# A change to a kernel

A Trainium2 kernel in raw Bass. Each change is traced through the code before it is run; then its result is given, and at the end why.

## The inputs

From the reference program:

~~~python
kernel_name = 'mk_prb_d1_jaxref_r8_866db7'
~~~

The reference program's inputs, by name, type and shape:

~~~text
L0_attn_x: float32 [8, 512, 128]
L0_attn_w_qkv: float32 [128, 3072]
L0_attn_w_out: float32 [1024, 128]
L0_attn_b_out: float32 [128]
L0_attn_logit_scale: float32 [16, 1, 1]
L0_ffn_Wqkv: float32 [6, 128, 3072]
L0_ffn_q_scale: float32 [6, 64]
L0_ffn_k_scale: float32 [6, 64]
L0_ffn_Wo: float32 [6, 1024, 128]
L0_ffn_ln_g: float32 [6, 128]
L0_ffn_ln_b: float32 [6, 128]
L0_ffn_W1: float32 [6, 128, 682]
L0_ffn_b1: float32 [6, 682]
L0_ffn_W2: float32 [6, 341, 128]
L0_ffn_b2: float32 [6, 128]
~~~

## The kernel

This version passes the check below. Parts that the changes do not touch are left out, as marked.

~~~python
from contextlib import ExitStack
import numpy as np
import concourse.bass as bass
from concourse import mybir
P = 128
ALU = mybir.AluOpType
ACT = mybir.ActivationFunctionType
F32 = mybir.dt.float32
I32 = mybir.dt.int32
BF16 = mybir.dt.bfloat16
X = mybir.AxisListType.X
DIM = 128
H, DH = 16, 64
PAIRS = H // 2
INNER = H * DH
WIN = 32
KEYS = 2 * WIN
SEQ = 512
NU = SEQ // P
NW = P // WIN
QK_SCALE = 8.0
MAX_LOG_SCALE = float(np.log(1.0 / 0.01))
NORM_FLOOR = 1e-24
EPS = 1e-5
FH = int(DIM * 4 * 2 / 3)
CH = [P, P, FH - 2 * P]
NC = len(CH)
ONES_ROW = 96
NEG = -1e30
RS = 11
RS_POOL = 12
TILES = H * NU
def build(nc, x_in, consts, a_logit, a_bout, a_wqk, a_wv, a_wo, l_wqk, l_wv, l_wo, l_scale, l_w1, l_w2, l_small, out):
    NB = x_in.shape[0]
    L = l_w1.shape[0]
    NBLK = NB * NU
    x_dram = x_in.rearrange("b (k p) d -> p (b k) d", p=P)
    out_dram = out.rearrange("b (k p) d -> b p k d", p=P)
    with ExitStack() as ctx:
        def sb(name, shape, dt=F32):
            return ctx.enter_context(nc.sbuf_tensor(name, shape, dt))
        credits = {}
        def sem(name, credit=0):
            s = ctx.enter_context(nc.semaphore(name))
            credits[name] = (s, credit)
            return s
        def at(name, n):
            return n + credits[name][1]
# ... lines 49 to 67 left out
        mh = sb("mh", [P, H, DIM])
# ... lines 69 to 89 left out
        ass = sb("ass", [P, 2, 2 * H])
        arn = sb("arn", [P, 2, 2 * H])
# ... lines 92 to 106 left out
        qTA = kflat[:, 0:PAIRS * SEQ].rearrange("p (h c) -> p h c", h=PAIRS)
        kTA = kflat[:, PAIRS * SEQ:2 * PAIRS * SEQ].rearrange("p (h c) -> p h c", h=PAIRS)
        pTA = t12[:].rearrange("p (s k q) -> p s k q", s=2, k=NU)
        eA = es[:].rearrange("p (s k) -> p s k", s=2)
        yA = y[:].rearrange("p h c -> p (h c)")
        xnb = pn[:, 0:SEQ]
        qkA, sqA = (qk[:], t1), (sq[:], t2)
        qnA = (qn[:], xw[:].rearrange("p u w d -> p (u w d)"))
# ... lines 115 to 122 left out
        ps = ctx.enter_context(nc.psum_tensor("ps", [P, 8 * 512], F32))
        def bank(n, w=1):
            return ps[:, 512 * n:512 * (n + w)]
        pool0, pool1, pool2, pool3 = bank(0, 2), bank(2, 2), bank(4, 2), bank(6, 2)
        ps_out, ps_x = bank(6), bank(7)
# ... lines 128 to 152 left out
        a_sq = sem("a_sq")
        a_ss = sem("a_ss")
        a_fl = sem("a_fl")
        a_gs = sem("a_gs")
        a_rs = sem("a_rs")
        a_dev = sem("a_dev")
        a_qn = sem("a_qn", 2)
        a_t = sem("a_t", 3)
# ... lines 161 to 168 left out
        a_ptsb = sem("a_ptsb")
        a_y = sem("a_y")
        a_ysb = sem("a_ysb")
# ... lines 172 to 229 left out
        def keys(odd, u):
            rows = slice(odd * DH, (odd + 1) * DH)
            return (kpad[rows].rearrange("p (a s) c -> p a s c", s=2)[:, :, odd, WIN + u * P:WIN + (u + 1) * P],
                    pool1[rows].rearrange("p (h c) -> p h c", h=PAIRS))
        def layer_blocks(eng, l, turn):
            g0 = l * NBLK
            for c in (-3, -2, -1):
                turn(g0, 0, c, False)
            if NB > 1:
                with eng.Fori(0, NB - 1) as b:
                    for c in range(NU):
                        turn(g0 + b * NU, b * NU, c, False)
            for c in range(NU):
                turn(g0 + (NB - 1) * NU, (NB - 1) * NU, c, True)
        def stages(c, last):
            return [c + k >= 0 and (not last or c + k < NU) for k in range(4)]
        def slot(h):
            return h % 2 * PAIRS + h // 2
        def heads(ap, n):
            return ap.rearrange("p (h d) -> p h d", h=n)
        def newton(pool, done, count, root, half, tmp):
            for step in range(RS_POOL):
                to, a, b, op = ((tmp, root, root, ALU.mult), (tmp, tmp, half, ALU.mult),
                                (tmp, c15[:], tmp, ALU.subtract), (root, root, tmp, ALU.mult))[step % 4]
                if step:
                    pool.wait_ge(done, count * RS_POOL + step)
                nc.gpsimd.tensor_tensor(to, a, b, op).then_inc(done, 1)
        def rsqrt(src, dst, tmp, calls, pre, const):
            steps = [0]
            def link(ins):
                steps[0] += 1
                ins.then_inc(s_rs, 1)
                if steps[0] < RS:
                    nc.vector.wait_ge(s_rs, calls * RS + steps[0])
# ... lines 264 to 272 left out
        def _(sp):
# ... lines 274 to 280 left out
            for b in range(NB):
                sp.dma_start(acc[:, b * SEQ:(b + 1) * SEQ].rearrange("p (k d) -> p k d", k=NU),
                             x_dram[:, b * NU:(b + 1) * NU, :]).then_inc(s_ld, 16)
            def attention_weights(wqk_dram, wv_dram, wo_dram):
                sp.dma_start(wqk[:], wqk_dram).then_inc(s_wa, 16)
                sp.dma_start(wv[:].rearrange("p h d -> p (h d)"), wv_dram).then_inc(s_wa, 16)
                sp.dma_start(wo[:].rearrange("p h d -> p (h d)"), wo_dram).then_inc(s_wa, 16)
            def layer_row(ap, l):
                return ap[bass.ds(l, 1)].rearrange("a p n -> (a p) n")
            def layer_attention_weights(l):
                attention_weights(layer_row(l_wqk, l), layer_row(l_wv, l), layer_row(l_wo, l))
            def ffn_weights(l):
                sp.dma_start(w1[:], layer_row(l_w1, l)).then_inc(s_wf, 16)
                sp.dma_start(w2[:].rearrange("p c d -> p (c d)"), layer_row(l_w2, l)).then_inc(s_wf, 16)
                sp.dma_start(sm[:], layer_row(l_small, l)).then_inc(s_wf, 16)
                sp.dma_start(qks[:].rearrange("p a d -> p (a d)"),
                             l_scale[bass.ds(l, 1)].rearrange("a n -> (a n)").partition_broadcast(P)).then_inc(s_wqs, 16)
# ... lines 298 to 308 left out
            with sp.Fori(0, NB) as b:
                sp.wait_ge(s_fin, b + 1)
                sp.dma_start(out_dram[bass.ds(b, 1)].rearrange("b p k d -> p (b k) d"),
                             x[:, bass.ds(b * SEQ, SEQ)].rearrange("p (k d) -> p k d", k=NU)).then_inc(s_out, 16)
            sp.wait_ge(s_out, 16 * NB)
        @block.gpsimd
        def _(pool):
            nc.gpsimd.memset(onesd[:], 1.0 / DIM).then_inc(s_avg, 1)
            nc.gpsimd.memset(c15[:], 1.5).then_inc(s_avg, 1)
            pool.wait_ge(s_avg, 2)
            with pool.Fori(0, NB) as b:
                pool.wait_ge(a_xn, b + 1)
                nc.gpsimd.tensor_copy(x[:, bass.ds(b * SEQ, SEQ)], xnb).then_inc(a_xcp, 1)
                for u in range(NU):
                    g = b * NU + u
                    pool.wait_ge(a_gs, g + 1)
                    newton(pool, a_rs, g, arn[:, u % 2], ass[:, u % 2], art[:, u % 2])
            pool.wait_ge(a_acc, at("a_acc", NB))
            nc.gpsimd.memset(xsT[:], 0.0).then_inc(s_zero, 1)
            nc.gpsimd.memset(kpad[:], 0.0).then_inc(s_zero, 1)
            def turn(g, lb, c, last):
                has = stages(c, last)
                if has[2]:
                    n = c + 2
                    for i in range(2):
                        half = slice(i * INNER, (i + 1) * INNER)
                        pool.wait_ge(l_rp, at("l_rp", (g + n) * 2 + (i + 1)))
                        rotated = nc.gpsimd.tensor_tensor(t1[:, half], t1[:, half], t2[:, half], ALU.add)
                    rotated.then_inc(l_rot, 1)
                    pool.wait_ge(l_rot, g + (n + 1))
                    pool.wait_ge(l_gs, g + (n + 1))
                    newton(pool, l_rs, g + n, rn[:], ss[:], rt[:])
                if has[1]:
                    n = c + 1
                    pool.wait_ge(l_rd, g + (n + 1))
                    pool.wait_ge(l_pt, at("l_pt", g + n))
                    nc.gpsimd.tensor_tensor(heads(pn[:], H), heads(es[:], H),
                                            rden[:].unsqueeze(2).to_broadcast([P, H, KEYS]), ALU.mult).then_inc(l_p, 1)
            with pool.Fori(0, L) as l:
                layer_blocks(pool, l, turn)
        @block.scalar
        def _(act):
            act.wait_ge(s_ld, 16 * (4 + NB))
            act.activation(identb[:], ident, ACT.Copy).then_inc(s_mask, 1)
            for m in range(2):
                act.activation(mask[:, m], cst[:, P + m * KEYS:P + (m + 1) * KEYS].unsqueeze(1)
                               .to_broadcast([P, H // 2, KEYS]), ACT.Copy).then_inc(s_mask, 1)
            act.wait_ge(s_sc, 1)
            act.activation(sc[:], sc[:], ACT.Exp).then_inc(s_sc, 1)
            act.wait_ge(s_sc, 2)
            with act.Fori(0, NB) as b:
                act.wait_ge(a_xt, b + 1)
                act.activation(xnT, ps_x, ACT.Copy).then_inc(a_xtsb, 1)
                for u in range(NU + 1):
                    if u < NU:
                        g = b * NU + u
                        act.wait_ge(a_qn, at("a_qn", g - 1))
                        for i in range(2):
                            act.wait_ge(a_pj, g * 2 + (i + 1))
                            act.activation(qkA[u % 2][:, i * INNER:(i + 1) * INNER], (pool0, pool1)[i], ACT.Copy).then_inc(a_qk, 1)
                        act.wait_ge(a_qk, at("a_qk", g * 2 + 2))
                        act.activation(sqA[u % 2], qkA[u % 2], ACT.Square).then_inc(a_sq, 1)
                    if u >= 1:
                        g = b * NU + (u - 1)
                        for i in range(2):
                            act.wait_ge(a_t, at("a_t", g * 2 + (i + 1)))
                            act.activation((qTA, kTA)[i][:, :, (u - 1) * P:u * P],
                                           (pool2, pool3)[i].rearrange("p (h c) -> p h c", h=PAIRS),
                                           ACT.Copy).then_inc(a_tsb, 1)
                for n in range(TILES + 2):
                    if n < TILES:
                        h = n // NU
                        act.wait_ge(a_nm, b * TILES + (n + 1))
                        if n >= 2:
                            act.wait_ge(a_pt, b * TILES + (n - 1))
                        act.activation(eA[:, n % 2], bank(sbank[n % 3]), ACT.Exp, bias=anm[:, n % 4:n % 4 + 1],
                                       scale=sc[:, h:h + 1], accum_out=aden[:, n % 4:n % 4 + 1]).then_inc(a_e, 1)
                    if 1 <= n <= TILES:
                        m = n - 1
                        h, qb = m // NU, m % NU
                        act.wait_ge(a_pt, b * TILES + (m + 1))
                        if h >= 2 and qb == 0:
                            act.wait_ge(a_y, b * H + (h - 1))
                        act.activation(pTA[:, h % 2, :, qb * P:(qb + 1) * P],
                                       bank(2 + m % 2).rearrange("p (k q) -> p k q", k=NU), ACT.Copy).then_inc(a_ptsb, 1)
                    if n >= NU + 1 and (n - 1) % NU == 0:
                        h = (n - 1) // NU - 1
                        act.wait_ge(a_y, b * H + (h + 1))
                        act.activation(yA[:, (h % 2) * SEQ:(h % 2 + 1) * SEQ], bank(4 + h % 2), ACT.Copy).then_inc(a_ysb, 1)
            def windows(u):
                a = xsT[:, u * P:u * P + KEYS]
                return bass.AP(a.tensor, a.offset, [list(a.ap[0]), [WIN, NW], [1, KEYS]])
            def copy_y(count, odd, done_y, copied, src):
                act.wait_ge(done_y, count)
                act.activation(y[:].rearrange("p (a s) (w q) -> p s w a q", s=2, w=NW)[:, odd],
                               src.rearrange("p (w a q) -> p w a q", w=NW, a=PAIRS), ACT.Copy).then_inc(copied, 1)
            def turn(g, lb, c, last):
                has = stages(c, last)
                if has[3]:
                    n = c + 3
                    act.wait_ge(l_xt, at("l_xt", g + (n - 1)))
                    act.activation(xin[:, n % 2], x[:, bass.ds((lb + n) * DIM, DIM)], ACT.Copy).then_inc(l_xin, 1)
                if has[2]:
                    n = c + 2
                    act.wait_ge(l_rp, at("l_rp", (g + n) * 2))
                    act.wait_ge(l_sq, at("l_sq", g + n))
                    act.wait_ge(l_pq, g + (n + 1))
                    act.activation(qk[:, 0:INNER], pool0, ACT.Copy).then_inc(l_q, 1)
                if has[2]:
                    n = c + 2
                    act.wait_ge(l_q, g + (n + 1))
                    act.wait_ge(l_ss, at("l_ss", g + n))
                    act.activation(sq[:, 0:INNER], qk[:, 0:INNER], ACT.Square)
                if has[2]:
                    n = c + 2
                    act.wait_ge(l_pk, g + (n + 1))
                    act.activation(qk[:, INNER:2 * INNER], pool1, ACT.Copy).then_inc(l_k, 1)
# ... lines 426 to 434 left out
                if has[0]:
                    n = c
                    act.wait_ge(l_pt, at("l_pt", g + (n + 1)))
                    act.activation(pT[:].rearrange("p h c -> p (h c)"), pool2, ACT.Copy).then_inc(l_pT, 1)
                if has[2]:
                    n = c + 2
# ... lines 441 to 446 left out
                if has[0]:
                    copy_y(g + (c + 1), 0, l_y0, l_y0sb, pool2)
                if has[3]:
                    n = c + 3
                    u = n % NU
                    act.wait_ge(l_xt, at("l_xt", g + (n + 1)))
                    act.activation(xsT[0:DH, WIN + u * P:WIN + (u + 1) * P], ps_x[0:DH, 0:P], ACT.Copy)
                    act.activation(xsT[DH:P, WIN + 1 + u * P:WIN + 1 + (u + 1) * P], ps_x[DH:P, 0:P],
                                   ACT.Copy).then_inc(l_xsT, 1)
                    act.wait_ge(l_xsT, g + (n + 1))
# ... lines 457 to 465 left out
            def ffn_in(n, b):
                act.wait_ge(f_xt, at("f_xt", n))
                act.activation(fin, x[:, bass.ds(b * SEQ, SEQ)], ACT.Copy).then_inc(f_in, 1)
            def ffn_copy(n):
                act.wait_ge(f_xt, at("f_xt", n + 1))
                act.activation(fT[0:DH, :], bank(0)[0:DH, :], ACT.Copy)
                act.activation(fT[DH:P, 1:SEQ], bank(0)[DH:P, 0:SEQ - 1], ACT.Copy).then_inc(f_T, 1)
            def ffn_square(n):
                act.wait_ge(f_d, n + 1)
                act.activation(fsq, fd, ACT.Square).then_inc(f_sq, 1)
            def ffn_gelu(n, c):
                act.wait_ge(f_u, at("f_u", n * NC + (c + 1)))
                act.wait_ge(f_h, at("f_h", n * NC + (c - 1)))
                act.activation(fg[0:CH[c], c % 2], bank((5, 7, 5)[c])[0:CH[c], :], ACT.Gelu,
                               bias=b1s[0:CH[c], NC + c:NC + c + 1]).then_inc(f_g, 1)
            act.wait_ge(s_zero, 2)
            act.wait_ge(a_xcp, at("a_xcp", NB))
            with act.Fori(0, L) as l:
# ... lines 484 to 487 left out
                act.wait_ge(f_xt, at("f_xt", l * NB + 1))
                act.activation(fT[DH:P, 0:1], xsT[DH:P, 0:1], ACT.Copy)
                ffn_copy(l * NB)
                if NB > 1:
# ... lines 492 to 494 left out
                def ffn_turn(n, b, more, further):
                    if more:
                        ffn_copy(n + 1)
                    ffn_gelu(n, 0)
                    if more:
                        ffn_square(n + 1)
                    ffn_gelu(n, 1)
                    if further:
                        ffn_in(n + 2, b + 2)
                    ffn_gelu(n, 2)
                if NB > 2:
                    with act.Fori(0, NB - 2) as b:
                        ffn_turn(l * NB + b, b, True, True)
                if NB > 1:
                    ffn_turn(l * NB + (NB - 2), NB - 2, True, False)
                ffn_turn(l * NB + (NB - 1), NB - 1, False, False)
        @block.vector
        def _(dve):
            def fold(n):
                dve.wait_ge(s_m, n + 1)
                nc.vector.tensor_copy(mh[:].rearrange("p h d -> p (h d)"), bank(2, 4)).then_inc(s_msb, 1)
            dve.wait_ge(s_ld, 16 * (4 + NB))
            nc.vector.tensor_scalar(sc[:], sc[:], MAX_LOG_SCALE, None, ALU.min).then_inc(s_sc, 1)
            nc.vector.memset(fh[DH:P, NC - 1], 0.0).then_inc(s_row, 1)
            dve.wait_ge(s_row, 1)
            nc.vector.memset(fh[ONES_ROW:ONES_ROW + 1, NC - 1], 1.0).then_inc(s_row, 1)
            fold(0)
            dve.wait_ge(s_sc, 2)
            with dve.Fori(0, NB) as b:
                for u in range(NU):
                    if u == 0:
                        dve.wait_ge(a_mv, at("a_mv", b))
                    stat = nc.vector.bn_stats(st[:, u], acc[:, bass.ds(b * SEQ + u * P, P)])
                stat.then_inc(a_st, 1)
                dve.wait_ge(a_st, b + 1)
                nc.vector.memset(rt[:, 0:NU], 0.0)
                for u in range(NU):
                    stat = nc.vector.bn_aggr(mv[:, bass.ds(b * NU + u, 1)].rearrange("p a s -> p (a s)"), st[:, u])
                stat.then_inc(a_mv, 1)
            dve.wait_ge(a_mv, at("a_mv", NB))
            rsqrt((mv[:, :, 1], av[:]), rstd[:], artmp[:], 0, ALU.add, EPS)
            dve.wait_ge(s_rs, RS)
            with dve.Fori(0, NB) as b:
                tokens = acc[:, bass.ds(b * SEQ, SEQ)]
                dve.wait_ge(a_xcp, at("a_xcp", b))
                nc.vector.tensor_tensor(heads(xnb, NU), heads(tokens, NU),
                                        mv[:, bass.ds(b * NU, NU), 0:1].to_broadcast([P, NU, DIM]), ALU.subtract).then_inc(a_dev, 1)
                dve.wait_ge(a_dev, b + 1)
                nc.vector.tensor_tensor(heads(xnb, NU), heads(xnb, NU),
                                        rstd[:, bass.ds(b * NU, NU)].unsqueeze(2).to_broadcast([P, NU, DIM]),
                                        ALU.mult).then_inc(a_xn, 1)
                for u in range(NU + 1):
                    if u < NU:
                        g = b * NU + u
                        half = ass[:, u % 2]
                        dve.wait_ge(a_sq, g + 1)
                        nc.vector.tensor_reduce(half, heads(sqA[u % 2], 2 * H), X, ALU.add).then_inc(a_ss, 1)
                        dve.wait_ge(a_ss, g + 1)
                        nc.vector.tensor_scalar(half, half, NORM_FLOOR, 0.5, ALU.max, ALU.mult).then_inc(a_fl, 1)
                        dve.wait_ge(a_fl, g + 1)
                        nc.vector.tensor_scalar(arn[:, u % 2].bitcast(I32), half.bitcast(I32), -0.5,
                                                float(0x5F3759DF - (1 << 22)), ALU.mult, ALU.add).then_inc(a_gs, 1)
                    if u >= 1:
                        g, v = b * NU + (u - 1), (u - 1) % 2
                        dve.wait_ge(a_rs, (g + 1) * RS_POOL)
                        dve.wait_ge(a_t, at("a_t", (g - 1) * 2))
                        nc.vector.tensor_tensor(heads(qnA[v], 2 * H), heads(qkA[v], 2 * H),
                                                arn[:, v].unsqueeze(2).to_broadcast([P, 2 * H, DH]), ALU.mult).then_inc(a_qn, 1)
                for n in range(TILES + 1):
                    if n < TILES:
                        h, i = n // NU, n % 4
                        dve.wait_ge(a_s, b * TILES + (n + 1))
                        nc.vector.tensor_reduce(amx[:, i:i + 1], bank(sbank[n % 3]), X, ALU.max).then_inc(a_mx, 1)
                        dve.wait_ge(a_mx, b * TILES + (n + 1))
                        nc.vector.tensor_scalar(anm[:, i:i + 1], amx[:, i:i + 1], sc[:, h:h + 1], -1.0,
                                                ALU.mult, ALU.mult).then_inc(a_nm, 1)
                    if n >= 1:
                        m, i = n - 1, (n - 1) % 4
                        dve.wait_ge(a_e, b * TILES + (m + 1))
                        nc.vector.reciprocal(ardn[:, i:i + 1], aden[:, i:i + 1]).then_inc(a_rd, 1)
                        dve.wait_ge(a_rd, b * TILES + (m + 1))
                        nc.vector.tensor_scalar(eA[:, m % 2], eA[:, m % 2], ardn[:, i:i + 1], None, ALU.mult).then_inc(a_p, 1)
                tokens_b = tokens.rearrange("p (k d) -> p k d", k=NU)
                nc.vector.tensor_tensor(tokens_b, tokens_b, boutb[:].unsqueeze(1).to_broadcast([P, NU, DIM]),
                                        ALU.add).then_inc(a_b, 1)
                dve.wait_ge(a_b, b + 1)
                dve.wait_ge(a_o, b + 1)
                nc.vector.tensor_tensor(tokens, tokens, ps_out, ALU.add).then_inc(a_acc, 1)
            FIRST = 1
            def scale_tables(l):
                dve.wait_ge(s_wqs, (l + 1) * 16)
                nc.vector.tensor_tensor(tabl[:, 0].rearrange("p b c d -> p b (c d)"), tab[:, 0].rearrange("p b c d -> p b (c d)"),
                                        qks[:].rearrange("p c d -> p (c d)").unsqueeze(1).to_broadcast([P, NU, 2 * DH]),
                                        ALU.mult)
                for lo, hi in ((0, DH // 2), (DH // 2, 0)):
                    t = nc.vector.tensor_tensor(tabl[:, 1, :, :, lo:lo + DH // 2], tab[:, 1, :, :, lo:lo + DH // 2],
                                                qks[:, :, hi:hi + DH // 2].unsqueeze(1).to_broadcast([P, NU, 2, DH // 2]),
                                                ALU.mult)
                t.then_inc(s_tab, 1)
                dve.wait_ge(s_tab, l + 1)
            def turn(g, lb, c, last):
                has = stages(c, last)
                def odd_keys(n):
                    dve.wait_ge(l_tk, at("l_tk", g + (n + 1)))
                    nc.vector.tensor_copy(*keys(1, n % NU)).then_inc(l_kT2, 1)
                if has[1] and not has[2]:
                    odd_keys(c + 1)
                if has[2]:
                    n = c + 2
                    u = n % NU
                    for i, copied in enumerate((l_q, l_k)):
                        if i == 1 and has[1]:
                            odd_keys(c + 1)
                        half = slice(i * INNER, (i + 1) * INNER)
                        q3, t13, t23 = (heads(a[:, half], H) for a in (qk, t1, t2))
                        dve.wait_ge(copied, g + (n + 1))
                        if i == 0:
                            dve.wait_ge(l_qn, at("l_qn", g + n))
                        nc.vector.tensor_tensor(t13, q3, tabl[:, 0, u, i].unsqueeze(1).to_broadcast([P, H, DH]), ALU.mult)
                        for lo, hi in ((0, DH // 2), (DH // 2, 0)):
                            sine = nc.vector.tensor_tensor(
                                t23[:, :, lo:lo + DH // 2], q3[:, :, hi:hi + DH // 2],
                                tabl[:, 1, u, i, lo:lo + DH // 2].unsqueeze(1).to_broadcast([P, H, DH // 2]), ALU.mult)
                        sine.then_inc(l_rp, 1)
                    dve.wait_ge(l_sq, at("l_sq", g + (n + 1)))
                    nc.vector.tensor_reduce(ss[:], heads(sq[:], 2 * H), X, ALU.add).then_inc(l_ss, 1)
                    dve.wait_ge(l_ss, at("l_ss", g + (n + 1)))
                    nc.vector.tensor_scalar(ss[:], ss[:], NORM_FLOOR, 0.5, ALU.max, ALU.mult).then_inc(l_fl, 1)
                    dve.wait_ge(l_fl, g + (n + 1))
                    nc.vector.tensor_scalar(rn[:].bitcast(I32), ss[:].bitcast(I32), -0.5, float(0x5F3759DF - (1 << 22)),
                                            ALU.mult, ALU.add).then_inc(l_gs, 1)
                if has[1]:
                    n = c + 1
                    dve.wait_ge(l_s, at("l_s", g + (n + 1)))
                    nc.vector.tensor_reduce(mx[:], heads(pool0, H), X, ALU.max).then_inc(l_mx, 1)
                    dve.wait_ge(l_mx, g + (n + 1))
                    dve.wait_ge(l_p, at("l_p", g + n))
                    nc.vector.tensor_tensor(heads(es[:], H), heads(pool0, H),
                                            mx[:].unsqueeze(2).to_broadcast([P, H, KEYS]), ALU.subtract).then_inc(l_sub, 1)
                if has[1]:
                    n = c + 1
                    dve.wait_ge(l_e, g + (n + 1))
                    nc.vector.tensor_reduce(den[:], heads(es[:], H), X, ALU.add).then_inc(l_den, 1)
                    dve.wait_ge(l_den, g + (n + 1))
                    nc.vector.reciprocal(rden[:], den[:]).then_inc(l_rd, 1)
                if has[0]:
                    n = c
                    dve.wait_ge(l_o, at("l_o", g + (n + 1)))
                    xb = x[:, bass.ds((lb + n) * DIM, DIM)]
                    nc.vector.tensor_tensor(xb, xb, ps_out[:, 0:DIM], ALU.add).then_inc(l_x, 1)
                if has[2]:
                    n = c + 2
                    dve.wait_ge(l_rs, (g + (n + 1)) * RS_POOL)
                    dve.wait_ge(l_tk, at("l_tk", g + n))
                    nc.vector.tensor_tensor(heads(qn[:], 2 * H), heads(t1, 2 * H),
                                            rn[:].unsqueeze(2).to_broadcast([P, 2 * H, DH]), ALU.mult).then_inc(l_qn, 1)
            def ffn_bias(l):
                dve.wait_ge(s_wf, (l + 1) * 48)
                nc.vector.tensor_scalar(w1s[:], w1[:], sm[:, 0:1], None, ALU.mult).then_inc(f_w, 1)
                dve.wait_ge(f_b, l + 1)
                for half in range(2):
                    c0 = half * NC
                    nc.vector.tensor_tensor(b1s[:, c0:c0 + NC - 1], sm[:, 2 + c0:1 + c0 + NC], bank(1)[:, c0:c0 + NC - 1], ALU.add)
                    last = nc.vector.tensor_tensor(b1s[0:CH[-1], c0 + NC - 1:c0 + NC], sm[0:CH[-1], 1 + c0 + NC:2 + c0 + NC],
                                                   bank(1)[0:CH[-1], c0 + NC - 1:c0 + NC], ALU.add)
                last.then_inc(f_bs, 1)
                dve.wait_ge(f_bs, l + 1)
            def ffn_deviation(n):
                dve.wait_ge(f_mu, n + 1)
                dve.wait_ge(f_xn, at("f_xn", n))
                nc.vector.tensor_tensor(fd, fT, bank(1), ALU.subtract).then_inc(f_d, 1)
            def ffn_rstd(n):
                dve.wait_ge(f_var, n + 1)
                rsqrt((bank(2)[:, 0:NU], ss[:, 0:NU]), rn[:, 0:NU], rt[:, 0:NU], n + FIRST, ALU.add, EPS)
                dve.wait_ge(s_rs, (n + (FIRST + 1)) * RS)
                for k in range(NU):
                    dg = nc.vector.tensor_scalar(fdg[:, k * P:(k + 1) * P], ident, rn[:, k:k + 1], float(DIM),
                                                 ALU.mult, ALU.mult)
                dg.then_inc(f_dg, 1)
            def ffn_norm(n):
                dve.wait_ge(f_bc, n + 1)
                dve.wait_ge(f_u, at("f_u", n * NC))
                nc.vector.tensor_tensor(fxn, fd, bank(3), ALU.mult).then_inc(f_xn, 1)
            def ffn_gate(n, c):
                dve.wait_ge(f_g, n * NC + (c + 1))
                if c == 0:
                    dve.wait_ge(f_o, at("f_o", n))
                nc.vector.scalar_tensor_tensor(out=fh[0:CH[c], c], in0=bank((4, 6, 4)[c])[0:CH[c], :],
                                               scalar=b1s[0:CH[c], c:c + 1], in1=fg[0:CH[c], c % 2],
                                               op0=ALU.add, op1=ALU.mult).then_inc(f_h, 1)
            def ffn_add(n, b):
                dve.wait_ge(f_o, at("f_o", n + 1))
                xb = x[:, bass.ds(b * SEQ, SEQ)]
                nc.vector.tensor_tensor(xb, xb, bank(6), ALU.add).then_inc(f_x, 1)
            with dve.Fori(0, L) as l:
                fold(l + 1)
# ... lines 691 to 711 left out
            with dve.Fori(0, NB) as b:
                xb = x[:, bass.ds(b * SEQ, SEQ)]
                nc.vector.tensor_tensor(xb, xb, acc[:, bass.ds(b * SEQ, SEQ)], ALU.add).then_inc(s_fin, 1)
        @block.tensor
        def _(pe):
            def fold(n):
                pe.wait_ge(s_wa, (n + 1) * 48)
                for h in range(H):
                    rows = slice(h % 2 * DH, (h % 2 + 1) * DH)
                    to = slot(h)
                    m = nc.tensor.matmul(bank(2 + to // 4)[:, to % 4 * DIM:(to % 4 + 1) * DIM], wv[rows, h // 2], wo[rows, h // 2],
                                         start=True, stop=True)
                m.then_inc(s_m, 1)
            def project(src, i, pool):
                for s in range(2):
                    m = nc.tensor.matmul(pool[:, s * 512:(s + 1) * 512], src,
                                         wqk[:, i * INNER + s * 512:i * INNER + (s + 1) * 512], start=True, stop=True)
                return m
            def transposes(i, pool, src):
                for a in range(PAIRS):
                    t = nc.tensor.transpose(pool[:, a * P:(a + 1) * P], src[:, i * INNER + a * P:i * INNER + (a + 1) * P], ident)
                return t
            pe.wait_ge(s_ld, 16 * (4 + NB))
            pe.wait_ge(s_avg, 1)
            pe.wait_ge(s_mask, 3)
            pe.wait_ge(s_row, 2)
            fold(0)
            pe.wait_ge(s_msb, 1)
            with pe.Fori(0, NB) as b:
                pe.wait_ge(a_xn, b + 1)
                for u in range(NU):
                    t = nc.tensor.transpose(ps_x[:, u * P:(u + 1) * P], xnb[:, u * P:(u + 1) * P], ident)
                t.then_inc(a_xt, 1)
                pe.wait_ge(a_xtsb, b + 1)
                for u in range(NU + 1):
                    if u < NU:
                        g = b * NU + u
                        pe.wait_ge(a_qk, at("a_qk", g * 2))
                        project(xnT[:, u * P:(u + 1) * P], 0, pool0).then_inc(a_pj, 1)
                        project(xnT[:, u * P:(u + 1) * P], 1, pool1).then_inc(a_pj, 1)
                    if u >= 1:
                        g = b * NU + (u - 1)
                        pe.wait_ge(a_qn, at("a_qn", g + 1))
                        pe.wait_ge(a_tsb, at("a_tsb", g * 2))
                        transposes(0, pool2, qnA[(u - 1) % 2]).then_inc(a_t, 1)
                        transposes(1, pool3, qnA[(u - 1) % 2]).then_inc(a_t, 1)
                pe.wait_ge(a_tsb, at("a_tsb", (b + 1) * (2 * NU)))
                def scores(n):
                    h, qb = n // NU, n % NU
                    rows = slice(h % 2 * DH, (h % 2 + 1) * DH)
                    if n >= 3:
                        pe.wait_ge(a_e, b * TILES + (n - 2))
                    nc.tensor.matmul(bank(sbank[n % 3]), qTA[rows, h // 2, qb * P:(qb + 1) * P], kTA[rows, h // 2, :],
                                     start=True, stop=True).then_inc(a_s, 1)
                scores(0)
                scores(1)
                for n in range(TILES + 2):
                    if n + 2 < TILES:
                        scores(n + 2)
                    if n < TILES:
                        pe.wait_ge(a_p, b * TILES + (n + 1))
                        if n >= 2:
                            pe.wait_ge(a_ptsb, b * TILES + (n - 1))
                        for k in range(NU):
                            t = nc.tensor.transpose(bank(2 + n % 2)[:, k * P:(k + 1) * P], eA[:, n % 2, k * P:(k + 1) * P], ident)
                        t.then_inc(a_pt, 1)
                    if n >= NU and n % NU == 0:
                        h = n // NU - 1
                        pe.wait_ge(a_ptsb, b * TILES + n)
                        for k in range(NU):
                            m = nc.tensor.matmul(bank(4 + h % 2), xnb[:, k * P:(k + 1) * P], pTA[:, h % 2, k, :],
                                                 start=(k == 0), stop=(k == NU - 1))
                        m.then_inc(a_y, 1)
                    if n >= NU + 1 and (n - 1) % NU == 0:
                        h = (n - 1) // NU - 1
                        pe.wait_ge(a_ysb, b * H + (h + 1))
                        for k in range(NU):
                            m = nc.tensor.matmul(ps_out[:, k * DIM:(k + 1) * DIM], yA[:, h % 2 * SEQ + k * P:h % 2 * SEQ + (k + 1) * P],
                                                 mh[:, slot(h)], start=(h == 0 and k == 0), stop=(h == H - 1), skip_group_check=True)
                        if h == H - 1:
                            m.then_inc(a_o, 1)
            def turn(g, lb, c, last):
                has = stages(c, last)
                if has[2]:
                    n = c + 2
                    u = n % NU
                    block_T = xsT[:, WIN + u * P:WIN + (u + 1) * P]
                    pe.wait_ge(l_xsT, g + (n + 1))
                    pe.wait_ge(l_sub, at("l_sub", g + (n - 1)))
                    project(block_T, 0, pool0).then_inc(l_pq, 1)
                    pe.wait_ge(l_y1sb, at("l_y1sb", g + (n - 2)))
                    project(block_T, 1, pool1).then_inc(l_pk, 1)
                if has[1]:
                    n = c + 1
                    pe.wait_ge(l_qn, at("l_qn", g + (n + 1)))
                    if has[2]:
                        pe.wait_ge(l_q, g + (n + 2))
                    else:
                        pe.wait_ge(l_sub, at("l_sub", g + n))
                    transposes(0, pool0, qn[:]).then_inc(l_tq, 1)
                if has[1]:
                    n = c + 1
                    if has[2]:
                        pe.wait_ge(l_k, g + (n + 2))
                    else:
                        pe.wait_ge(l_y1sb, at("l_y1sb", g + (n - 1)))
                    transposes(1, pool1, qn[:]).then_inc(l_tk, 1)
                if has[0]:
                    n = c
                    pe.wait_ge(l_p, at("l_p", g + (n + 1)))
                    pe.wait_ge(l_y0sb, at("l_y0sb", g + n))
                    for a in range(PAIRS):
                        t = nc.tensor.transpose(pool2[:, a * P:(a + 1) * P], pn[:, a * P:(a + 1) * P], ident)
                    t.then_inc(l_pt, 1)
                if has[2]:
                    n = c + 2
                    pe.wait_ge(l_xdup, g + (n + 1))
                    for w in range(NW):
                        t = nc.tensor.transpose(ps_x[:, w * DIM:(w + 1) * DIM], xdup[:, w].rearrange("p a k -> p (a k)"), ident)
                    t.then_inc(l_xw, 1)
                if has[1]:
# ... lines 833 to 837 left out
                    for s in range(2):
                        nc.tensor.matmul(pool0[:, s * 512:(s + 1) * 512], identb[:],
                                         mask[:, 0 if u == 0 else 1].rearrange("p h k -> p (h k)"), start=True, stop=False,
                                         skip_group_check=True)
                    for a in range(PAIRS):
                        for w in range(NW):
                            key0 = u * P + w * WIN
                            m = nc.tensor.matmul(pool0[w * WIN:(w + 1) * WIN, a * 2 * KEYS:(a + 1) * 2 * KEYS],
                                                 qT[:, a, w * WIN:(w + 1) * WIN], kpad[:, 2 * a:2 * a + 2, key0:key0 + KEYS],
                                                 start=False, stop=True, skip_group_check=True)
                    m.then_inc(l_s, 1)
                if has[0]:
                    n = c
                    pe.wait_ge(l_pT, g + (n + 1))
                    pe.wait_ge(l_xwsb, at("l_xwsb", g + (n + 1)))
                    windows_times(0, n, pool2).then_inc(l_y0, 1)
                if has[3]:
                    n = c + 3
                    pe.wait_ge(l_xin, g + (n + 1))
                    pe.wait_ge(l_xwsb, at("l_xwsb", g + n))
                    nc.tensor.transpose(ps_x[:, 0:P], xin[:, n % 2], ident).then_inc(l_xt, 1)
                if has[0]:
                    n = c
# ... lines 861 to 866 left out
                if has[0]:
# ... lines 868 to 870 left out
                    for odd in range(2):
                        if odd:
                            pe.wait_ge(l_y1sb, at("l_y1sb", g + (n + 1)))
                        for h in range(odd, H, 2):
                            m = nc.tensor.matmul(ps_out[:, 0:DIM], y[:, h], mh[:, slot(h)], start=(h == 0), stop=(h == H - 1))
                    m.then_inc(l_o, 1)
            def windows_times(odd, n, pool):
                rows = slice(odd * KEYS, (odd + 1) * KEYS)
                for w in range(NW):
                    m = nc.tensor.matmul(pool[:, w * PAIRS * WIN:(w + 1) * PAIRS * WIN], xw[rows, n % NU, w],
                                         pT[rows, :, w * WIN:(w + 1) * WIN], start=True, stop=True)
                return m
            def ffn_mean(n):
                pe.wait_ge(f_in, n + 1)
                for k in range(NU):
                    t = nc.tensor.transpose(bank(0)[:, k * P:(k + 1) * P], fin[:, k * P:(k + 1) * P], ident)
                t.then_inc(f_xt, 1)
                pe.wait_ge(f_T, n + 1)
                nc.tensor.matmul(bank(1), onesd[:], fT, start=True, stop=True).then_inc(f_mu, 1)
            def ffn_variance(n):
                pe.wait_ge(f_sq, n + 1)
                for k in range(NU):
                    m = nc.tensor.matmul(bank(2)[:, k:k + 1], fsq[:, k * P:(k + 1) * P], onesd[:, 0:1], start=True, stop=True)
                m.then_inc(f_var, 1)
            def ffn_spread(n):
                pe.wait_ge(f_dg, n + 1)
                nc.tensor.matmul(bank(3), onesd[:], fdg, start=True, stop=True).then_inc(f_bc, 1)
            def ffn_up(n, c):
                if c == 0:
                    pe.wait_ge(f_xn, at("f_xn", n + 1))
                elif c == 1:
                    pe.wait_ge(f_x, at("f_x", n))
                else:
                    pe.wait_ge(f_h, at("f_h", n * NC + 1))
                for half in range(2):
                    m = nc.tensor.matmul(bank((4, 6, 4)[c] + half)[0:CH[c], :],
                                         w1s[:, half * FH + c * P:half * FH + c * P + CH[c]], fxn, start=True, stop=True)
                m.then_inc(f_u, 1)
            def ffn_down(n):
                pe.wait_ge(f_h, at("f_h", n * NC + NC))
                for k in range(NU):
                    for c in range(NC):
                        rows = P if c < NC - 1 else ONES_ROW + 1
                        m = nc.tensor.matmul(bank(6)[:, k * DIM:(k + 1) * DIM], fh[0:rows, c, k * P:(k + 1) * P],
                                             w2[0:rows, c], start=(c == 0), stop=(c == NC - 1))
                m.then_inc(f_o, 1)
# ... lines 917 to 953 left out
    half = np.arange(0, DH, 2, dtype=np.float32)
# ... lines 955 to 966 left out
def pairs_of_heads(w):
    lead = w.shape[:-2]
    n = w.shape[-1]
    w = w.reshape(*lead, PAIRS, P, n)
    return np.ascontiguousarray(np.moveaxis(w, -3, -2)).reshape(*lead, P, PAIRS * n)
def kernel(**inputs):
# ... lines 973 to 977 left out
    L = wqkv.shape[0]
# ... lines 979 to 985 left out
    for half in range(2):
# ... lines 987 to 1007 left out
    aps = {k: nc.dram_tensor(f"in_{k}", v.shape, F32, kind="ExternalInput").ap() for k, v in arrays.items()}
    out = nc.dram_tensor("out_0_dram", x_in.shape, F32, kind="ExternalOutput").ap()
# ... lines 1010 to 1013 left out
~~~

## The check

Each version is built for the chip and then run in the instruction-level simulator with its race detector on. The run must end, and the outputs must be finite and agree with the reference within bounds. A version can fail by a data race, a semaphore race, a deadlock, NaN or inf, wrong values, a read of memory that it has not written, or a refusal by the build. The simulator fills memory that was never written with NaN and refuses most reads of bytes that still belong to an earlier tile. The race detector takes semaphore waits and drains, with what follows from them, as order. Queue order serves between TensorE's matmuls and transposes, except in the row-tile case below; on another engine it does not order a compute instruction's write after an earlier compute instruction's read, whatever the distance. It also counts as data races, when nothing orders them, two engines on one PSUM bank and 32-partition quadrant, reads included; two matmuls from different row tiles of one tiling mode into one bank and quadrant; and two Pool instructions in which different Q7 cores both read or both write the same 16 partitions, the cores being counted from each operand's start partition. A wait on an engine's compute instruction covers its earlier compute instructions. Most reads of SBUF or PSUM bytes last written under another tensor's name are refused, padding included.

## Change 1, to the kernel above

~~~diff
--- before.py
+++ after.py
@@ -359,7 +359,7 @@
             with act.Fori(0, NB) as b:
                 act.wait_ge(a_xt, b + 1)
                 act.activation(xnT, ps_x, ACT.Copy).then_inc(a_xtsb, 1)
-                for u in range(NU + 1):
+                for u in range(NU + 2):
                     if u < NU:
                         g = b * NU + u
                         act.wait_ge(a_qn, at("a_qn", g - 1))
@@ -368,14 +368,14 @@
                             act.activation(qkA[u % 2][:, i * INNER:(i + 1) * INNER], (pool0, pool1)[i], ACT.Copy).then_inc(a_qk, 1)
                         act.wait_ge(a_qk, at("a_qk", g * 2 + 2))
                         act.activation(sqA[u % 2], qkA[u % 2], ACT.Square).then_inc(a_sq, 1)
-                    if u >= 1:
-                        g = b * NU + (u - 1)
+                    if u >= 2:
+                        g = b * NU + (u - 2)
                         for i in range(2):
                             act.wait_ge(a_t, at("a_t", g * 2 + (i + 1)))
-                            act.activation((qTA, kTA)[i][:, :, (u - 1) * P:u * P],
+                            act.activation((qTA, kTA)[i][:, :, (u - 2) * P:(u - 1) * P],
                                            (pool2, pool3)[i].rearrange("p (h c) -> p h c", h=PAIRS),
                                            ACT.Copy).then_inc(a_tsb, 1)
-                for n in range(TILES + 2):
+                for n in range(TILES + 2 * NU):
                     if n < TILES:
                         h = n // NU
                         act.wait_ge(a_nm, b * TILES + (n + 1))
@@ -391,8 +391,8 @@
                             act.wait_ge(a_y, b * H + (h - 1))
                         act.activation(pTA[:, h % 2, :, qb * P:(qb + 1) * P],
                                        bank(2 + m % 2).rearrange("p (k q) -> p k q", k=NU), ACT.Copy).then_inc(a_ptsb, 1)
-                    if n >= NU + 1 and (n - 1) % NU == 0:
-                        h = (n - 1) // NU - 1
+                    if n >= 2 * NU and n % NU == 0:
+                        h = n // NU - 2
                         act.wait_ge(a_y, b * H + (h + 1))
                         act.activation(yA[:, (h % 2) * SEQ:(h % 2 + 1) * SEQ], bank(4 + h % 2), ACT.Copy).then_inc(a_ysb, 1)
             def windows(u):
@@ -543,23 +543,29 @@
                 nc.vector.tensor_tensor(heads(xnb, NU), heads(xnb, NU),
                                         rstd[:, bass.ds(b * NU, NU)].unsqueeze(2).to_broadcast([P, NU, DIM]),
                                         ALU.mult).then_inc(a_xn, 1)
-                for u in range(NU + 1):
-                    if u < NU:
-                        g = b * NU + u
-                        half = ass[:, u % 2]
-                        dve.wait_ge(a_sq, g + 1)
-                        nc.vector.tensor_reduce(half, heads(sqA[u % 2], 2 * H), X, ALU.add).then_inc(a_ss, 1)
-                        dve.wait_ge(a_ss, g + 1)
-                        nc.vector.tensor_scalar(half, half, NORM_FLOOR, 0.5, ALU.max, ALU.mult).then_inc(a_fl, 1)
-                        dve.wait_ge(a_fl, g + 1)
-                        nc.vector.tensor_scalar(arn[:, u % 2].bitcast(I32), half.bitcast(I32), -0.5,
-                                                float(0x5F3759DF - (1 << 22)), ALU.mult, ALU.add).then_inc(a_gs, 1)
-                    if u >= 1:
-                        g, v = b * NU + (u - 1), (u - 1) % 2
-                        dve.wait_ge(a_rs, (g + 1) * RS_POOL)
-                        dve.wait_ge(a_t, at("a_t", (g - 1) * 2))
-                        nc.vector.tensor_tensor(heads(qnA[v], 2 * H), heads(qkA[v], 2 * H),
-                                                arn[:, v].unsqueeze(2).to_broadcast([P, 2 * H, DH]), ALU.mult).then_inc(a_qn, 1)
+                def norms(u):
+                    g = b * NU + u
+                    half = ass[:, u % 2]
+                    dve.wait_ge(a_sq, g + 1)
+                    nc.vector.tensor_reduce(half, heads(sqA[u % 2], 2 * H), X, ALU.add).then_inc(a_ss, 1)
+                    dve.wait_ge(a_ss, g + 1)
+                    nc.vector.tensor_scalar(half, half, NORM_FLOOR, 0.5, ALU.max, ALU.mult).then_inc(a_fl, 1)
+                    dve.wait_ge(a_fl, g + 1)
+                    nc.vector.tensor_scalar(arn[:, u % 2].bitcast(I32), half.bitcast(I32), -0.5,
+                                            float(0x5F3759DF - (1 << 22)), ALU.mult, ALU.add).then_inc(a_gs, 1)
+                def normalize(u):
+                    g, v = b * NU + u, u % 2
+                    dve.wait_ge(a_rs, (g + 1) * RS_POOL)
+                    dve.wait_ge(a_t, at("a_t", (g - 1) * 2))
+                    nc.vector.tensor_tensor(heads(qnA[v], 2 * H), heads(qkA[v], 2 * H),
+                                            arn[:, v].unsqueeze(2).to_broadcast([P, 2 * H, DH]), ALU.mult).then_inc(a_qn, 1)
+                for u in range(0, NU, 2):
+                    norms(u)
+                    if u:
+                        normalize(u - 1)
+                    norms(u + 1)
+                    normalize(u)
+                normalize(NU - 1)
                 for n in range(TILES + 1):
                     if n < TILES:
                         h, i = n // NU, n % 4
@@ -743,18 +749,18 @@
                     t = nc.tensor.transpose(ps_x[:, u * P:(u + 1) * P], xnb[:, u * P:(u + 1) * P], ident)
                 t.then_inc(a_xt, 1)
                 pe.wait_ge(a_xtsb, b + 1)
-                for u in range(NU + 1):
+                for u in range(NU + 2):
                     if u < NU:
                         g = b * NU + u
                         pe.wait_ge(a_qk, at("a_qk", g * 2))
                         project(xnT[:, u * P:(u + 1) * P], 0, pool0).then_inc(a_pj, 1)
                         project(xnT[:, u * P:(u + 1) * P], 1, pool1).then_inc(a_pj, 1)
-                    if u >= 1:
-                        g = b * NU + (u - 1)
+                    if u >= 2:
+                        g = b * NU + (u - 2)
                         pe.wait_ge(a_qn, at("a_qn", g + 1))
                         pe.wait_ge(a_tsb, at("a_tsb", g * 2))
-                        transposes(0, pool2, qnA[(u - 1) % 2]).then_inc(a_t, 1)
-                        transposes(1, pool3, qnA[(u - 1) % 2]).then_inc(a_t, 1)
+                        transposes(0, pool2, qnA[u % 2]).then_inc(a_t, 1)
+                        transposes(1, pool3, qnA[u % 2]).then_inc(a_t, 1)
                 pe.wait_ge(a_tsb, at("a_tsb", (b + 1) * (2 * NU)))
                 def scores(n):
                     h, qb = n // NU, n % NU
@@ -765,7 +771,7 @@
                                      start=True, stop=True).then_inc(a_s, 1)
                 scores(0)
                 scores(1)
-                for n in range(TILES + 2):
+                for n in range(TILES + 2 * NU + 1):
                     if n + 2 < TILES:
                         scores(n + 2)
                     if n < TILES:
@@ -775,20 +781,21 @@
                         for k in range(NU):
                             t = nc.tensor.transpose(bank(2 + n % 2)[:, k * P:(k + 1) * P], eA[:, n % 2, k * P:(k + 1) * P], ident)
                         t.then_inc(a_pt, 1)
-                    if n >= NU and n % NU == 0:
-                        h = n // NU - 1
-                        pe.wait_ge(a_ptsb, b * TILES + n)
-                        for k in range(NU):
-                            m = nc.tensor.matmul(bank(4 + h % 2), xnb[:, k * P:(k + 1) * P], pTA[:, h % 2, k, :],
-                                                 start=(k == 0), stop=(k == NU - 1))
-                        m.then_inc(a_y, 1)
-                    if n >= NU + 1 and (n - 1) % NU == 0:
-                        h = (n - 1) // NU - 1
-                        pe.wait_ge(a_ysb, b * H + (h + 1))
-                        for k in range(NU):
-                            m = nc.tensor.matmul(ps_out[:, k * DIM:(k + 1) * DIM], yA[:, h % 2 * SEQ + k * P:h % 2 * SEQ + (k + 1) * P],
-                                                 mh[:, slot(h)], start=(h == 0 and k == 0), stop=(h == H - 1), skip_group_check=True)
-                        if h == H - 1:
+                    h, k = n // NU - 1, n % NU
+                    if 0 <= h < H:
+                        if k == 0:
+                            pe.wait_ge(a_ptsb, b * TILES + n)
+                        m = nc.tensor.matmul(bank(4 + h % 2), xnb[:, k * P:(k + 1) * P], pTA[:, h % 2, k, :],
+                                             start=(k == 0), stop=(k == NU - 1))
+                        if k == NU - 1:
+                            m.then_inc(a_y, 1)
+                    h, k = (n - 1) // NU - 2, (n - 1) % NU
+                    if 0 <= h < H:
+                        if k == 0:
+                            pe.wait_ge(a_ysb, b * H + (h + 1))
+                        m = nc.tensor.matmul(ps_out[:, k * DIM:(k + 1) * DIM], yA[:, h % 2 * SEQ + k * P:h % 2 * SEQ + (k + 1) * P],
+                                             mh[:, slot(h)], start=(h == 0 and k == 0), stop=(h == H - 1), skip_group_check=True)
+                        if h == H - 1 and k == NU - 1:
                             m.then_inc(a_o, 1)
             def turn(g, lb, c, last):
                 has = stages(c, last)
~~~

### Trace

1. The diff, hunk by hunk.
 - ACT, first loop: range NU + 2; the pool2/pool3 copies into `qTA`/`kTA` move to block u - 2; `a_t`, `a_tsb`.
 - ACT, tile loop: range TILES + 2*NU; header only.
 - ACT, `yA` copy: runs at n % NU == 0 with h = n//NU - 2; `a_y`, `a_ysb`, banks 4/5.
 - DVE: the norm loop becomes `norms`/`normalize` in a stepped loop; `ass`, `arn`, `qnA`.
 - PE, first loop: transposes move to block u - 2; `a_qn`, `a_tsb`, `a_t`.
 - PE, tile loop: range TILES + 2*NU + 1; the y and ps_out matmuls are spread one k per trip, with `a_ptsb`, `a_y`, `a_ysb`, `a_o`.

2. DVE order. With NU = 4 the new loop gives norms 0, norms 1, normalize 0, norms 2, normalize 1, norms 3, normalize 2, normalize 3. The old loop gave norms 0; norms 1, normalize 0; norms 2, normalize 1; norms 3, normalize 2; normalize 3. The two are identical. Inside, g is the block itself in both functions and v = u % 2, so `a_rs` at (g+1)*12 and `a_t` at (g-1)*2 keep their meaning.

3. PE first loop, slots. At u = 2 it transposes block 0 out of `qnA[u % 2]` = slot 0; at u = 5 block 3 out of slot 1. Parity of u and u - 2 agree. Eight `a_t` increments are made per b, as `a_t` counts assume. ACT writes columns (u-2)*P to (u-1)*P, so 0..127 up to 384..511: complete.

4. Can the later transposes let DVE overwrite `qnA` early? normalize(g) waits for real `a_t` of 2(g-1), meaning blocks up to g-2 are transposed. normalize(2) overwrites slot 0 only after `a_t` = 2, which PE gives at u = 2. Closed by `dve.wait_ge(a_t, at("a_t", (g - 1) * 2))`.

5. Does this phase lock up? b = 0.
 - PE u = 0, 1 projects; `a_qk` 2 comes from ACT u = 0. ACT u = 1 waits real `a_qn` 0.
 - PE u = 2 projects after `a_qk` 4, then waits `a_qn` 1. DVE reaches normalize(0) after `a_sq` 2, given by ACT u = 1.
 - ACT u = 2 waits `a_qn` 1 and `a_pj` 5, 6, gives `a_sq` 3, then waits `a_t` 1 and 2 from PE u = 2.
 - DVE norms(2) needs `a_sq` 3; normalize(1) gives `a_qn` 2. ACT u = 3 needs that and gives `a_sq` 4, then waits `a_t` 3, 4. PE u = 3 needs `a_qn` 2 and `a_tsb` 2, already given.
 - normalize(2) needs `a_t` 2; PE u = 4 needs `a_qn` 3 and `a_tsb` 4; normalize(3) needs `a_t` 4; PE u = 5 needs `a_qn` 4 and `a_tsb` 6.
 Every wait looks backwards. For b = 1, ACT u = 0 waits `a_qn` 3 and PE waits `a_qk` 8, both met.

6. PSUM in that phase: transposes of block g+1 into banks 4-7 wait `a_tsb` 2(g+1), so ACT has read block g. Bank 7 as ps_x was read before `a_xtsb`. Before any score matmul PE still waits `a_tsb` (b+1)*8, which is also after every pool0/pool1 copy on ACT.

7. y matmuls by trip. Head h occupies n = 4h+4 .. 4h+7, k = 0..3. Head 0: n = 4..7; head 15: n = 64..67. At k = 0 PE waits `a_ptsb` n = 4h+4, so all four query blocks of `pTA[:, h % 2]` are written; later k need no further wait. When may ACT overwrite that slot? For head h+2, at m = 4h+8, ACT waits `a_y` = h+1, incremented on k = 3. Closed by `if h >= 2 and qb == 0`.

8. Does that wait block? ACT trip n = 4h+9 asks for PE trip 4h+7. PE trip 4h+7 needs `a_e` 4h+7, `a_p` 4h+8 and `a_ptsb` 4h+6. The Exp of tile 4h+7 and the copy of tile 4h+5 precede that ACT trip. DVE, to give `a_p` 4h+8, first needs scores of tile 4h+8, issued in PE trip 4h+6. No cycle.

9. `yA` copies: n = 8, 12, .., 68 give h = 0 .. 15; n = 72 lies outside the range of 72 trips, so exactly 16 `a_ysb` increments. The copy of h at n = 4h+8 waits `a_y` h+1 from PE trip 4h+7, needing Exp 4h+7, already issued on ACT. PE uses `yA` at n = 4h+9 .. 4h+12 after `a_ysb` h+1. The last head is n = 69..72 in a range of 73 trips, and `a_o` fires at n = 72. Negative h at n = 0 (-3) and small n is excluded by `0 <= h < H`.

10. Does bank 4 + h%2 collide or get cleared? Head h+2 starts at PE n = 4h+12, while PE passed the wait for `a_ysb` h+1 at n = 4h+9. During ACT's read of head h, PE writes head h+1 in the other bank. Overwriting `yA[h % 2]` for h+2 waits `a_y` h+3 (PE trip 4h+15), after the last read at 4h+12. Closed.

11. Accumulation flags. The Trainium skill's PSUM page says a first_mm clears bits over the whole bank. The y group is now spread over four trips, interleaved with transposes to banks 2/3, ps_out in bank 6 and scores in `sbank`, whose values are in left-out lines; trips of one head were already separated from the next by scores, and ps_out was already open across them in bank 6. Could `sbank` contain 4 or 5? In the passing code scores(n+2) at n = 5 restarts a bank while ACT may be reading bank 4, with no PE wait on `a_ysb` before it, and with 3 tiles rotating each would clash with a head's bank; that would be a bank race there. So `sbank` avoids them. ps_out keeps start only at h = 0, k = 0; the other columns find clear bits and overwrite, and later heads accumulate in the same order.

12. A group check on the y matmuls: they carry no `skip_group_check`. The groups in banks 4 and 5 do not overlap in time (head h ends at 4h+7, h+1 starts at 4h+8), and no other start touches an open bank. No conflict shows, though the Trainium skill does not say how open groups are tracked.

13. Row tiles: scores use 64-row tiles, y and ps_out all 128 rows, in different banks; tile reuse of `sbank` is guarded by `a_e`.

14. Edges of b. Next `xnb` write on DVE follows `dve.wait_ge(a_o, b + 1)`, and `a_o` at n = 72 covers all y reads of `xnb`. Next pool2 writes follow the `a_ysb` wait for h = 15; bank 6 is rewritten after `a_xn`, which follows the ps_out add. ACT's next write into `t1`/`t2`, if `t12` spans them, follows its `a_y` wait for head 15. After the last b, `s_zero` sits behind `a_acc`. The names h, k reused in PE do not disturb `scores`, which sets its own h.

15. Weighing: no fault found. The riskiest access is the spread y group in bank 4 + h%2 against ACT's copy, closed by `pe.wait_ge(a_ysb, b * H + (h + 1))` at n = 4h+9, three trips before reuse. The remaining doubt is a group check on the interleaved group. The forecast is a pass.

Verdict before the run: it passes the check (chance of passing: 92 in 100).

### Result

The version passed the check.

## Why change 1 passed

A near version deadlocked:

~~~text
DeadlockException: Deadlock detected!
simulate(): machine quiescent with 10 timeline(s) still parked — deadlock:
  Core 0: ACT waits for PE, PE waits for ACT.
  The program has branches, so an instruction said to be still to come may never run.
  Core 0: ACT is stuck at I-1586 (Activation, kernel.py:397): a_y (Sem141) is 16 and must be >= 17. PE I-3775 (Matmult, kernel.py:788) adds 1 on each pass of its loop, and PE is stuck in that loop at I-5734; 15 more instructions would add to it.
[cut]
~~~

From that version to this one:

~~~diff
--- before.py
+++ after.py
@@ -376,5 +376,5 @@
                                            (pool2, pool3)[i].rearrange("p (h c) -> p h c", h=PAIRS),
                                            ACT.Copy).then_inc(a_tsb, 1)
-                for n in range(TILES + 2 * NU + 1):
+                for n in range(TILES + 2 * NU):
                     if n < TILES:
                         h = n // NU
~~~

The easiest place to break is the end of the tile loop, where ACT and PE run different numbers of trips. TILES is 64 and NU is 4. ACT's `for n in range(TILES + 2 * NU):` gives n = 0 to 71, and `if n >= 2 * NU and n % NU == 0:` fires at n = 8, 12, ..., 68. That makes 16 copies, for h = 0 to 15. PE needs one trip more, n = 72, for k = 3 of head 15; its `if 0 <= h < H:` bars any extra head.

The near version ran ACT to n = 72. ACT's condition has no upper bound, so h became 72 // 4 - 2 = 16, and `act.wait_ge(a_y, b * H + (h + 1))` asked for 17 at b = 0. PE adds 16 to `a_y` per b, one at each head's k = 3. The message says just this: `a_y` is 16 and must be >= 17. The 17th increment belongs to the next b, where PE, after its wait on `a_xn`, meets `pe.wait_ge(a_xtsb, b + 1)`, which only ACT can satisfy; that this is PE's stuck wait is likely, since the message does not name it.

The rule comes from the code: within one b, a wait may ask for no more increments than its partner makes before it needs the waiter again.

The trace in hindsight. Step 9 decided it: it counted 16 `yA` copies, put n = 72 outside ACT's 72 trips, and kept it inside PE's 73, exactly the edge where the near version hung. Steps 7, 8 and 10 recount correctly. 

Step 11 placed `sbank` by inference from the passing code, as its values are left out. Step 12 left the group check open, and step 14 left the extent of `t12` conditional. The pass settles these for the build and the simulator; a chip run is not run. Step 15 ranked the bank 4/5 reuse as riskiest, while the near version shows the last trip to be an equally easy place to break.

To carry over. When a software-pipelined loop is deepened on two engines, evaluate each guard at the last trip of each engine's own range, and check that every wait count there is one the partner reaches in the same outer iteration, above all where a guard has no upper bound.
